# Start-up query and key remainders moved into a PSUM bank, first feed-forward weight correction split by column half, and start-up and tail steps retimed

A Trainium2 kernel in raw Bass, reviewed for correctness before it was run.

## The reference

~~~python
import numpy as np
import jax
import jax.numpy as jnp
def _softmax(x, axis=-1):
    return jax.nn.softmax(x, axis=axis)
def _gelu(x):
    return jax.nn.gelu(x, approximate=True)
def _silu(x):
    return jax.nn.silu(x)
def _sigmoid(x):
    return jax.nn.sigmoid(x)
def _layernorm(x, axis=-1, eps=1e-05):
    m = jnp.mean(x, axis=axis, keepdims=True)
    v = jnp.var(x, axis=axis, keepdims=True)
    return (x - m) / jnp.sqrt(v + eps)
def _scatter_add(tgt, idx, src, axis=0):
    return tgt.at[idx].add(src)
def _segment_sum(src, seg, n):
    return jax.ops.segment_sum(src, seg, n)
kernel_name = 'mk_cond_seq_d2_seqx_r4_0ed798'
def setup_inputs(seed: int=0):
    np.random.seed(seed)
    _w = jnp.asarray
    def _rec_inputs():
        import jax
        import jax.numpy as jnp
        _rk = jax.random.key(seed)
        x = -0.000125 + 0.9999 * jax.random.normal(jax.random.fold_in(_rk, 1), (8, 512, 256), jnp.float32)
        _lenS = 512 - jax.random.randint(jax.random.fold_in(_rk, 7), (8,), 0, max(1, 512 // 4) + 1, jnp.int32)
        _lenS2 = 512 - jax.random.randint(jax.random.fold_in(_rk, 8), (8,), 0, max(1, 512 // 4) + 1, jnp.int32)
        itok_B_0_15 = jax.random.randint(jax.random.fold_in(_rk, 11), (8,), 0, 16, jnp.int32)
        itok_B_34_63 = jax.random.randint(jax.random.fold_in(_rk, 13), (8,), 34, 64, jnp.int32)
        fside_Bx16xSxS_0 = -1.47943e-05 + 1.00017 * jax.random.normal(jax.random.fold_in(_rk, 14), (8, 16, 512, 512), jnp.float32)
        _validS = jnp.arange(512)[None, :] < _lenS[:, None]
        _validS2 = jnp.arange(512)[None, :] < _lenS2[:, None]
        _causal = jnp.tril(jnp.ones((512, 512), dtype=bool))
        mask_Bx1xSxS_bk0 = jnp.logical_not(jnp.broadcast_to(_validS[:, None, None, :], (8, 1, 512, 512)))
        return (x, itok_B_0_15, itok_B_34_63, fside_Bx16xSxS_0, mask_Bx1xSxS_bk0)
    x, itok_B_0_15, itok_B_34_63, fside_Bx16xSxS_0, mask_Bx1xSxS_bk0 = _rec_inputs()
    def _L0_cond_setup():
        import jax, jax.numpy as jnp
        import numpy as np
        B, S, D = (32, 256, 256)
        A = 64
        E = 16
        LN_EPS = 1e-05
        key = jax.random.key(seed)
        ks = jax.random.split(key, 10)
        s = lambda fan_in: 1.0 / np.sqrt(fan_in)
        return {'hidden_states': jax.random.normal(ks[0], (B, S, D), dtype=jnp.float32), 'domain_id': jax.random.randint(ks[1], (B,), 0, E, dtype=jnp.int64), 'down_W': jax.random.uniform(ks[2], (A, D), jnp.float32, -s(D), s(D)), 'down_b': jax.random.uniform(ks[3], (A,), jnp.float32, -s(D), s(D)), 'up_W': jax.random.uniform(ks[4], (D, A), jnp.float32, -s(A), s(A)), 'up_b': jax.random.uniform(ks[5], (D,), jnp.float32, -s(A), s(A)), 'expert_W': jax.random.uniform(ks[6], (E, A, A), jnp.float32, -s(A), s(A)), 'expert_b': jax.random.uniform(ks[7], (E, A), jnp.float32, -s(A), s(A)), 'domain_emb': jax.random.normal(ks[8], (E, A), dtype=jnp.float32), 'ln_gamma': jnp.ones((D,), jnp.float32), 'ln_beta': jnp.zeros((D,), jnp.float32)}
    _L0_cond_all = _L0_cond_setup()
    _L0_cond_in = {k: v for k, v in _L0_cond_all.items() if k in ('down_W', 'down_b', 'up_W', 'up_b', 'expert_W', 'expert_b', 'domain_emb', 'ln_gamma', 'ln_beta')}
    del _L0_cond_all
    def _L1_cond_setup():
        import jax, jax.numpy as jnp
        import numpy as np
        import math
        D_MODEL = 256
        N_HEAD = 16
        HEAD_DIM = D_MODEL // N_HEAD
        D_FF = 1024
        NUM_STEPS = 100.0
        RESCALE = 4000.0
        EPS = 1e-05
        def _sin_emb(t):
            half = D_MODEL // 2
            x = t.astype(jnp.float32) / NUM_STEPS * RESCALE
            freqs = jnp.exp(jnp.arange(half, dtype=jnp.float32) * (-math.log(10000.0) / (half - 1)))
            e = x[:, None] * freqs[None, :]
            return jnp.concatenate([jnp.sin(e), jnp.cos(e)], axis=-1)
        def _ln(x):
            m = jnp.mean(x, axis=-1, keepdims=True)
            v = jnp.var(x, axis=-1, keepdims=True)
            return (x - m) / jnp.sqrt(v + EPS)
        def _gelu2(x):
            return x * jax.nn.sigmoid(1.702 * x)
        key = jax.random.key(seed)
        ks = jax.random.split(key, 24)
        B, S, D, F = (4, 128, D_MODEL, D_FF)
        std = 0.02
        inp = {'src': jax.random.normal(ks[0], (B, S, D), dtype=jnp.float32), 'src_mask': jax.random.randint(ks[1], (B, 1, S, S), 0, 2).astype(bool), 'timestep': jax.random.randint(ks[2], (B,), 0, 100, dtype=jnp.int32), 'attention_bias': jax.random.normal(ks[3], (B, N_HEAD, S, S), dtype=jnp.float32), 'W_ada': jax.random.normal(ks[4], (D, 2 * D), dtype=jnp.float32) * std, 'b_ada': jnp.zeros((2 * D,), dtype=jnp.float32), 'Wq': jax.random.normal(ks[5], (D, D), dtype=jnp.float32) * std, 'bq': jnp.zeros((D,), dtype=jnp.float32), 'Wk': jax.random.normal(ks[6], (D, D), dtype=jnp.float32) * std, 'bk': jnp.zeros((D,), dtype=jnp.float32), 'Wv': jax.random.normal(ks[7], (D, D), dtype=jnp.float32) * std, 'bv': jnp.zeros((D,), dtype=jnp.float32), 'Wo': jax.random.normal(ks[8], (D, D), dtype=jnp.float32) * std, 'bo': jnp.zeros((D,), dtype=jnp.float32), 'W1': jax.random.normal(ks[9], (D, F), dtype=jnp.float32) * std, 'b1': jnp.zeros((F,), dtype=jnp.float32), 'W2': jax.random.normal(ks[10], (F, D), dtype=jnp.float32) * std, 'b2': jnp.zeros((D,), dtype=jnp.float32), 'g2': jnp.ones((D,), dtype=jnp.float32), 'beta2': jnp.zeros((D,), dtype=jnp.float32)}
        return inp
    _L1_cond_all = _L1_cond_setup()
    _L1_cond_in = {k: v for k, v in _L1_cond_all.items() if k in ('W_ada', 'b_ada', 'Wq', 'bq', 'Wk', 'bk', 'Wv', 'bv', 'Wo', 'bo', 'W1', 'b1', 'W2', 'b2', 'g2', 'beta2')}
    del _L1_cond_all
    return {'x': x, 'itok_B_0_15': itok_B_0_15, 'itok_B_34_63': itok_B_34_63, 'fside_Bx16xSxS_0': fside_Bx16xSxS_0, 'mask_Bx1xSxS_bk0': mask_Bx1xSxS_bk0, 'L0_cond_down_W': _L0_cond_in['down_W'], 'L0_cond_down_b': _L0_cond_in['down_b'], 'L0_cond_up_W': _L0_cond_in['up_W'], 'L0_cond_up_b': _L0_cond_in['up_b'], 'L0_cond_expert_W': _L0_cond_in['expert_W'], 'L0_cond_expert_b': _L0_cond_in['expert_b'], 'L0_cond_domain_emb': _L0_cond_in['domain_emb'], 'L0_cond_ln_gamma': _L0_cond_in['ln_gamma'], 'L0_cond_ln_beta': _L0_cond_in['ln_beta'], 'L1_cond_W_ada': _L1_cond_in['W_ada'], 'L1_cond_b_ada': _L1_cond_in['b_ada'], 'L1_cond_Wq': _L1_cond_in['Wq'], 'L1_cond_bq': _L1_cond_in['bq'], 'L1_cond_Wk': _L1_cond_in['Wk'], 'L1_cond_bk': _L1_cond_in['bk'], 'L1_cond_Wv': _L1_cond_in['Wv'], 'L1_cond_bv': _L1_cond_in['bv'], 'L1_cond_Wo': _L1_cond_in['Wo'], 'L1_cond_bo': _L1_cond_in['bo'], 'L1_cond_W1': _L1_cond_in['W1'], 'L1_cond_b1': _L1_cond_in['b1'], 'L1_cond_W2': _L1_cond_in['W2'], 'L1_cond_b2': _L1_cond_in['b2'], 'L1_cond_g2': _L1_cond_in['g2'], 'L1_cond_beta2': _L1_cond_in['beta2']}
def reference(x, itok_B_0_15, itok_B_34_63, fside_Bx16xSxS_0, mask_Bx1xSxS_bk0, L0_cond_down_W, L0_cond_down_b, L0_cond_up_W, L0_cond_up_b, L0_cond_expert_W, L0_cond_expert_b, L0_cond_domain_emb, L0_cond_ln_gamma, L0_cond_ln_beta, L1_cond_W_ada, L1_cond_b_ada, L1_cond_Wq, L1_cond_bq, L1_cond_Wk, L1_cond_bk, L1_cond_Wv, L1_cond_bv, L1_cond_Wo, L1_cond_bo, L1_cond_W1, L1_cond_b1, L1_cond_W2, L1_cond_b2, L1_cond_g2, L1_cond_beta2):
    import jax
    import jax.numpy as jnp
    def _L0_cond_ref(hidden_states, domain_id, down_W, down_b, up_W, up_b, expert_W, expert_b, domain_emb, ln_gamma, ln_beta):
        import jax, jax.numpy as jnp
        import numpy as np
        B, S, D = (32, 256, 256)
        A = 64
        E = 16
        LN_EPS = 1e-05
        residual = hidden_states
        hidden = jnp.einsum('bsd,ad->bsa', hidden_states, down_W) + down_b
        hidden = jax.nn.gelu(hidden, approximate=False)
        valid = (domain_id >= 0) & (domain_id < E)
        idx = jnp.clip(domain_id, 0, E - 1)
        Wsel = expert_W[idx]
        bsel = expert_b[idx]
        expert_out = jnp.einsum('bsa,boa->bso', hidden, Wsel) + bsel[:, None, :]
        domain_output = jnp.where(valid[:, None, None], expert_out, hidden)
        hidden = domain_output + domain_emb[idx][:, None, :]
        hidden = jnp.einsum('bsa,da->bsd', hidden, up_W) + up_b
        x = hidden + residual
        mu = jnp.mean(x, axis=-1, keepdims=True)
        var = jnp.mean(jnp.square(x - mu), axis=-1, keepdims=True)
        return (x - mu) * jax.lax.rsqrt(var + LN_EPS) * ln_gamma + ln_beta
    def _L1_cond_ref(src, src_mask, timestep, attention_bias, W_ada, b_ada, Wq, bq, Wk, bk, Wv, bv, Wo, bo, W1, b1, W2, b2, g2, beta2):
        import jax, jax.numpy as jnp
        import numpy as np
        import math
        D_MODEL = 256
        N_HEAD = 16
        HEAD_DIM = D_MODEL // N_HEAD
        D_FF = 1024
        NUM_STEPS = 100.0
        RESCALE = 4000.0
        EPS = 1e-05
        def _sin_emb(t):
            half = D_MODEL // 2
            x = t.astype(jnp.float32) / NUM_STEPS * RESCALE
            freqs = jnp.exp(jnp.arange(half, dtype=jnp.float32) * (-math.log(10000.0) / (half - 1)))
            e = x[:, None] * freqs[None, :]
            return jnp.concatenate([jnp.sin(e), jnp.cos(e)], axis=-1)
        def _ln(x):
            m = jnp.mean(x, axis=-1, keepdims=True)
            v = jnp.var(x, axis=-1, keepdims=True)
            return (x - m) / jnp.sqrt(v + EPS)
        def _gelu2(x):
            return x * jax.nn.sigmoid(1.702 * x)
        B, S, D = src.shape
        emb = jax.nn.silu(_sin_emb(timestep)) @ W_ada + b_ada
        scale, shift = jnp.split(emb[:, None, :], 2, axis=-1)
        x = _ln(src) * (1.0 + scale) + shift
        q = (x @ Wq + bq).reshape(B, S, N_HEAD, HEAD_DIM).transpose(0, 2, 1, 3)
        k = (x @ Wk + bk).reshape(B, S, N_HEAD, HEAD_DIM).transpose(0, 2, 1, 3)
        v = (x @ Wv + bv).reshape(B, S, N_HEAD, HEAD_DIM).transpose(0, 2, 1, 3)
        scores = jnp.einsum('bhqd,bhkd->bhqk', q / math.sqrt(HEAD_DIM), k)
        scores = scores + attention_bias
        scores = jnp.where(src_mask, -jnp.inf, scores.astype(jnp.float32))
        probs = jax.nn.softmax(scores, axis=-1).astype(v.dtype)
        ctx = jnp.einsum('bhqk,bhkd->bhqd', probs, v)
        ctx = ctx.transpose(0, 2, 1, 3).reshape(B, S, D)
        x = x + (ctx @ Wo + bo)
        h = _ln(x) * g2 + beta2
        ff = _gelu2(h @ W1 + b1) @ W2 + b2
        return x + ff
    x = _L0_cond_ref(x, itok_B_0_15, L0_cond_down_W, L0_cond_down_b, L0_cond_up_W, L0_cond_up_b, L0_cond_expert_W, L0_cond_expert_b, L0_cond_domain_emb, L0_cond_ln_gamma, L0_cond_ln_beta)
    x = _L1_cond_ref(x, mask_Bx1xSxS_bk0, itok_B_34_63, fside_Bx16xSxS_0, L1_cond_W_ada, L1_cond_b_ada, L1_cond_Wq, L1_cond_bq, L1_cond_Wk, L1_cond_bk, L1_cond_Wv, L1_cond_bv, L1_cond_Wo, L1_cond_bo, L1_cond_W1, L1_cond_b1, L1_cond_W2, L1_cond_b2, L1_cond_g2, L1_cond_beta2)
    return x
_drawn_inputs = setup_inputs
def setup_inputs(seed=0):
    import zlib
    import numpy as np
    out = dict(_drawn_inputs(seed))
    spreads = {'L0_cond_ln_gamma': (1.0, 0.2),
     'L0_cond_ln_beta': (0.0, 0.1),
     'L1_cond_b_ada': (0.0, 0.1),
     'L1_cond_bq': (0.0, 0.8),
     'L1_cond_bk': (0.0, 0.8),
     'L1_cond_bv': (0.0, 0.268),
     'L1_cond_bo': (0.0, 0.1),
     'L1_cond_b1': (0.0, 0.1),
     'L1_cond_b2': (0.0, 0.1),
     'L1_cond_g2': (1.0, 0.6),
     'L1_cond_beta2': (0.0, 0.684)}
    factors = {'fside_Bx16xSxS_0': 8.0, 'L0_cond_down_b': 8.0, 'L1_cond_Wq': 8.0, 'L1_cond_Wk': 8.0}
    for name, (base, spread) in spreads.items():
        noise = np.random.default_rng([zlib.crc32(name.encode()), seed]).standard_normal(out[name].shape)
        drawn = base * np.exp(spread * noise) if base else spread * noise
        out[name] = jnp.asarray(drawn.astype(out[name].dtype))
    for name, factor in factors.items():
        out[name] = (out[name] * factor).astype(out[name].dtype)
    return out
~~~

## The kernel before

This version passed the check below.

Parts that the change does not touch are left out, as marked.

~~~python
from contextlib import ExitStack
import numpy as np
import concourse.bass as bass
from concourse import mybir
F32 = mybir.dt.float32
BF16 = mybir.dt.bfloat16
I32 = mybir.dt.int32
U8 = mybir.dt.uint8
ALU = mybir.AluOpType
ACT = mybir.ActivationFunctionType
P = 128
B, S, D = 8, 512, 256
H, HD = 16, 16
A, E = 64, 16
F = 1024
EPS = 1e-5
CH = 256
NCH = B * S // CH
CT = D // P
FT = F // P
GH = 4
NG = H // GH
TI = 2 * H
TG = 2 * GH
KT = S // P
LAG = 3
PARTS = dict(q=(0, 1, 2, 0, 1, 2, 0, 1), k=(1, 2, 0, 2, 0, 1, 0, 1))
NB = 8
XR = 4
MASKED = 1e30
BIG = 3.0e38
K_SLOTS = 5
DVE_MOVES = (9, 11, 12, 14, 16, 18, 21, 24, 25, 26, 28)
LAST_DVE_MOVES = DVE_MOVES + (30,)
RUNS = [(0, 3, 1), (48, 3, 2), (96, 2, 0)]
PE_AT = dict(up=0.3, v=(1.0, 2.0), q=(8.6, 10.0), xt1=13.0, k=(15.6, 16.3), down=21.6,
             pv=(13.6, 21.6, 29.6, 5.6), spread=(22.3, 6.3))
ACT_AT = dict(q=(11.0, 12.3), widen=(18.3, 2.3), spread=(23.6, 7.0), k=(17.0, 18.0), xT1=14.0, gelu=26.6)
DVE_AT = dict(x1=1.6, st0=2.3, mv0=2.6, v=3.0, n1=4.0, n2=6.3, st1=7.0, mv1=7.6, m1=8.3, m2=10.6, q=(11.6, 13.0),
              k=(17.6, 18.6), recip=(17.6, 1.6), ctx=(24.6, 8.6))
SP_AT = dict(tail=1.0, x=3.0, q=13.6, stack=(17.0, 19.0, 26.0), mask=12.0, mod=12.3, xt=27.0, k=19.6,
             keys=(20.3, 22.0, 27.0))
POOL_AT = dict(rs0=6, rs1=8, xs=10, mask=16, rs2=16)
MID = dict(wo=(21.0, 21.6), x2=22.6, st2=23.6, mv2=24.3, copy=25.0, hn=27.0, ht=28.6)
FIRST_AT = dict(k_hi=3.6, rest=(1.3, 5.0), mid=(2.3, 6.6), low=(3.3, 7.6))
EXPERTS_AT = dict(turn=9.6, spread=11.6, fold=(15.0, 20.0, 25.0), copy=(17.0, 22.3, 27.3))
DVE_FIRST = dict(x1=4.6, st0=5.0, mv0=5.3, n1=6.6, n2=8.0, st1=8.6, mv1=9.0, m1=9.6, m2=10.6)
FFN = dict(hT=30.0, w1=(3.0, 4.0, 8.0, 9.0, 13.0, 13.6, 17.6, 18.3), tanh=(5.0, 9.6, 14.3, 19.0),
           gate=(6.0, 10.3, 15.3, 19.6), w2=(19.0, 20.0, 23.6, 24.6, 25.6, 26.0, 27.0, 28.0), out=29.6, store=31.0)
W1_AT = dict(sums=(8.0, 9.0, 10.0, 15.0, 15.6, 16.6), scale=(18.6, 20.3), lift=(21.0, 22.0))
GATE = 1.702 / 2
LAST = NCH
VEC = {"bq": 0, "bk": 2, "g2": 4, "beta2": 6, "b1": 8, "down_b": 16, "freq": 17}
TWO_PI = 2 * np.pi
C1 = 6.28125
C2 = float(np.round((TWO_PI - C1) * 2**21) / 2**21)
C3 = float(TWO_PI - C1 - C2)
MAGIC = 1.5 * 2.0**23
PI_IN = 3.1415925
def stages(i):
    return dict(attn=0 <= i < NCH, prev=1 <= i <= NCH, nxt=0 <= i + 1 < NCH, pre=0 <= i + 2 < NCH,
                qv=0 <= i + 1 < NCH, down=i % 2 == 1 and 0 <= i + 3 < NCH)
def mid_at(m):
    at = MID
    if m == NCH - 2:
        at = dict(wo=(10.0, 10.3), x2=11.6, st2=12.3, mv2=13.3, copy=14.0, hn=16.0, ht=17.3)
    if m == NCH - 1:
        at = dict(wo=(9.6, 10.0), x2=10.3, st2=10.6, mv2=11.0, copy=11.3, hn=12.0, ht=12.3)
    return absolute(at, m + 1)
def ffn_at(f):
    at, i = dict(FFN, hT=FFN["hT"] - TI), f + 2
    if f == NCH - 3:
        at = dict(at, w1=(0.3, 1.0, 2.0, 3.0, 5.0, 5.3, 10.6, 11.0), tanh=(2.3, 4.3, 7.0, 12.3),
                  gate=(3.3, 5.3, 8.0, 13.3), w2=(5.6, 8.0, 12.0, 15.3, 16.0, 16.6, 17.0, 18.0), out=19.3, store=20.0)
    if f == NCH - 2:
# ... lines 76 to 109 left out
def build(nc, x, x_t, t_tok, e_tok, bias, mask, downT, upT, up_b, experts, gamma, beta,
# ... lines 111 to 116 left out
    def dram(name, shape, dt):
        return nc.dram_tensor(name, shape, dt, kind="Internal").ap()
# ... lines 119 to 123 left out
    with ExitStack() as ctx:
        def sb(name, shape, dt=F32):
            return ctx.enter_context(nc.sbuf_tensor(name, shape, dt))
        def ps(name):
            return ctx.enter_context(nc.psum_tensor(name, [P, 512], F32))
        def sem(name):
            return ctx.enter_context(nc.semaphore(name))
# ... lines 131 to 210 left out
        tp = [ps("tp0"), ps("tp1")]
        pv = ps("pv")
        la, lb, lc = ps("la"), ps("lb"), ps("lc")
        def norm_bank(a):
            return sc[0] if a == 1 else la
        def q_bank(c):
            return tp[0] if c == 0 else lb
        def v_bank(c):
            return lc if c == 0 else lb
        def k_bank(c):
            return sc[1] if c == 1 else lb
        def early_bank(what, m):
            return {("k0", 0): tp[0], ("k1", 0): pv, ("q0", 0): tp[1],
                    ("k0", 1): la, ("k1", 1): pv, ("q0", 1): tp[0]}[what, m]
        k_first = ctxn[:, :, :].rearrange("p c t -> p (c t)")
        q_first = rin
        q_picked = pt1[:, 0:GH * CH].rearrange("p (h t) -> p h t", h=GH)
        k_rest = hT
        def rows_out(a):
            return {0: outb[:, :].rearrange("p (j n) -> p j n", j=2), 1: hn}.get(a, xm)
        def w1_bank(f, p):
            banks = {NCH - 1: (lc, sc[0], sc[1], tp[0]), NCH - 2: (lc, lb, lc, lb), NCH - 3: (lc, lb, lc, lc)}
            return banks.get(f, (lc, lc, lc, lc))[p]
        def w2_rows(f, j):
            return pv[:, 0:D] if f == NCH - 1 and j == 1 else la[:, j * D:(j + 1) * D]
        def w1_fix_bank(half):
            return (lc, la)[half]
        def inverse_bank(ri):
            return sc[0] if ri == 2 * NCH - 1 else pv
        def tanh_of(f, p):
            return mask_f[:, p % 2, :] if f == NCH - 1 else th[:, :]
        names = """
            vec_in down_in ada_in up_in norm_in k_w_in q_w_in v_w_in b2_in wo_in w1_in w2_in expert0_in experts_in
            idx_ready setup_act setup_chain eff0 eff emb_sum emb_ready emb_out turned0 turned spread0
            spread fold_sum folded scaled w1_parts p_w1_sums a_w1_scaled d_w1 mask_in mask_ready masked
            sc_ready smax probs pt_ready copied_v copied_a pv_done x_in x1_in xt_in p_down
            a_gelu p_up d_x1 d_mv0 g_rs0 mod_in d_mv1 g_rs1 d_xm p_xt1 a_xt1 p_q p_k a_q0 a_q1 a_k0 a_k1
            d_qr d_kr d_q d_k p_v d_v g_xs q_out pre_chain mid_chain pool_chain
            d_recip a_wide p_rin a_rin d_ctx p_wo d_x2 a_x2 d_mv2 g_rs2 d_hn p_ht a_hT g_x2 p_w1 a_th d_act
            p_w2 d_out p_w2_half d_out_half out_half_out out_out eff_parts mod0_in zeros gated fold1_sum folded1 xt_second_in v_zero modt_sum modt_ready half_p half_hi half_rest half_mid half_lo k0_first k1_first q0_first q0_picked of_head""".split()
        s = {n: sem(n) for n in names}
        bias_in = [sem(f"bias_in{n}") for n in range(NB)]
# ... lines 253 to 258 left out
        def _(sp):
# ... lines 260 to 283 left out
            def store_early_keys(c, m):
                if m == 0:
                    sp.wait_ge(s["half_lo"], 2)
                else:
                    sp.wait_ge(s["d_k"], c + 1)
                cols = slice(m * CH, (m + 1) * CH)
                sp.dma_start(k_d[c, m, 0:3].rearrange("n p t -> p n t"), kb[c][:, :, cols]).then_inc(k_out[c % 2][m], 16)
                sp.dma_start(k_d[c, m, 3:5].rearrange("n p t -> p n t"), kb[c][:, 0:2, cols]).then_inc(k_out[c % 2][m], 16)
            def load_queries(i, g):
                wait(sp, s["sc_ready"], TI * (i - 1) + TG * (g + 1))
# ... lines 294 to 354 left out
            for n in (slice(0, 2), slice(2, 3)):
                sp.dma_start(q_d[0, 1, n].rearrange("n p t -> p n t"), qb[:, n, CH:2 * CH]).then_inc(s["q_out"], 16)
            load_mod(1)
            store_early_keys(1, 1)
# ... lines 359 to 364 left out
            load("b2_in", [(b2_r[:, :], b2.to_broadcast([P, D]))])
            sp.wait_ge(s["half_lo"], 1)
            sp.dma_start(q_d[0, 0].rearrange("n p t -> p n t"), qb[:, :, 0:CH]).then_inc(q0_out, 16)
            store_early_keys(0, 0)
            store_early_keys(1, 0)
            load_queries(0, 2)
            load_keys(0, 2)
            load_bias(NB + 2)
            def body(i, attn, prev, nxt, pre, qv, down):
                a, c = i + 2, i + 1
                AT = SP_AT
                def steps(t, at):
                    n = H * i + int(t) // 2 + 5
                    if t % 2 == 0 and NB + 3 <= n < NCH * H:
                        load_bias(n)
                    if i == 0 and t == 14.0:
                        load("w1_in", [(w1_s[:, :, :], w1.rearrange("(c p) n -> p c n", p=P))])
                    if i == 1 and t == 4.0:
                        load("w2_in", [(w2_s[:, :, :], w2.rearrange("(c p) n -> p c n", p=P))])
                    if i == 0 and t == 19.6:
                        load_keys(0, 0)
                    if attn and t == (13.0 if i == 0 else AT["tail"]):
                        load_queries(i, NG - 1)
                        if i % 2 == 0:
                            load_keys(i // 2, NG - 1)
                    if pre and a + 1 < NCH and t == AT["x"]:
                        load_x(a + 1)
                    if qv and t == AT["q"]:
                        store_queries(c)
                    if nxt and t in AT["stack"]:
                        load_queries(i + 1, AT["stack"].index(t))
                    if nxt and t == AT["mask"]:
                        load_mask(i + 1)
# ... lines 398 to 403 left out
                    if nxt and i % 2 == 1 and t in AT["keys"]:
                        load_keys((i + 1) // 2, AT["keys"].index(t))
                    for f in range(max(0, i - 2), min(i, NCH)):
                        when = ffn_at(f)
# ... lines 408 to 425 left out
        def _(pool):
            count = [0]
            def link(ins):
                count[0] += 1
                ins.then_inc(s["pool_chain"], 1)
                pool.wait_ge(s["pool_chain"], count[0])
            link(pool.memset(down_w[:, :, A:P], 0.0))
# ... lines 433 to 437 left out
            def mask_head(i, hh):
# ... lines 439 to 441 left out
                tile = bias_s[:, n % NB, :, :]
                pool.tensor_tensor(tile, mask_f[:, :, :], tile, ALU.subtract).then_inc(s["masked"], 1)
            def mask_half(hh, j):
                pool.wait_ge(bias_in[hh], 16)
                pool.wait_ge(s["mask_ready"], 1)
                tile = bias_s[:, hh, j, :]
                pool.tensor_tensor(tile, mask_f[:, j, :], tile, ALU.subtract).then_inc(s["masked"], 1)
            def convert_mask(i):
                pool.wait_ge(s["mask_in"], 16 * (i + 1))
# ... lines 451 to 482 left out
            ok, bad = sm[:, 2, 0:B], sm[:, 3, 0:B]
            def effective(b0, b1, part):
                n = b1 - b0
                okb = ok[0:A, b0:b1].unsqueeze(2).to_broadcast([A, n, A + 1])
# ... lines 487 to 518 left out
            def body(i, attn, prev, nxt, pre, qv, down):
                a, m = i + 2, i - 1
                AT = POOL_AT
# ... lines 522 to 545 left out
        def _(pe):
# ... lines 547 to 648 left out
            def fold_expert(b, bank, j):
                return pe.matmul(bank[0:A + 1, j * D:(j + 1) * D], ew_t0[:, b, :] if b < 2 else ew_t[:, b - 2, :], up_w, start=True, stop=True)
            def keep_busy(times):
                for n in range(times):
                    pe.matmul(lb[:, 0:2 * P], th[:, 0:P], th[:, 2 * P:4 * P], start=True, stop=True)
            pe.wait_ge(s["zeros"], 1)
            keep_busy(9)
            pe.wait_ge(s["vec_in"], 64)
            pe.wait_ge(s["down_in"], 32)
            adapter_down(0, 0)
            adapter_down(0, 1)
            put_rows(0)
            keep_busy(3)
            pe.wait_ge(s["eff0"], 1)
            turn_experts(0, 2, pv, "turned0")
            pe.wait_ge(s["up_in"], 32)
            pe.wait_ge(s["spread0"], 1)
            fold_expert(0, tp[1], 0).then_inc(s["fold_sum"], 1)
            pe.wait_ge(s["folded"], 1)
            adapter_up(0)
            fold_expert(1, sc[1], 0).then_inc(s["fold1_sum"], 1)
            put_rows(1)
            adapter_up(1)
            embedding()
            adapter_down(1, 0)
            adapter_down(1, 1)
            keep_busy(7)
            turn_modulation()
            turn_rows(0)
            turn_rows(1)
            early_parts(0)
            early_parts(1)
            def body(i, attn, prev, nxt, pre, qv, down):
                a, c = i + 2, i + 1
                AT = PE_AT
                def norm_steps(t):
# ... lines 685 to 692 left out
                    if qv and t in AT["q"]:
                        if t == AT["q"][0]:
                            pe.wait_ge(s["d_v"], 1 if i == 0 else c + 1)
                        queries(c, AT["q"].index(t))
                    if i == 0 and t == EXPERTS_AT["turn"]:
                        pe.wait_ge(s["eff"], 2)
                        pe.wait_ge(s["d_v"], 2)
                        turn_experts(2, B, lc, "turned")
                    if i == 0 and t in EXPERTS_AT["fold"]:
                        fold_late(EXPERTS_AT["fold"].index(t))
                    if i == 0 and t == 3.0:
                        pe.wait_ge(s["d_q"], 1)
                    if i == 0 and t in (4.0, 5.0):
                        if t == 4.0:
                            pe.wait_ge(s["v_w_in"], 48)
                            pe.wait_ge(s["d_k"], 2)
                        values(1, int(t) - 4)
                    if i == 0 and t in (6.0, 6.6):
                        values(0, (6.0, 6.6).index(t))
                    if qv and i > 0 and t in AT["v"]:
                        if t == AT["v"][0]:
                            pe.wait_ge(s["a_xt1"], c + 1)
                            pe.wait_ge(s["d_k"], c + 1)
                            pe.wait_ge(s["d_v"], c)
                            wait(pe, s["a_hT"], i - 1)
                        values(c, AT["v"].index(t))
                    if pre and t in AT["k"]:
                        if t == AT["k"][0]:
                            pe.wait_ge(s["a_xt1"], a + 1)
                            pe.wait_ge(s["d_q"], c + 1)
                        keys(a, AT["k"].index(t))
                    if pre and t == AT["xt1"]:
                        turn_rows(a)
                def shift_sums(half, piece):
                    cols = slice(half * 512, (half + 1) * 512)
                    if piece > 0:
                        last = pe.matmul(w1_fix_bank(half)[:, :], shift_w[:, piece - 1, :], w1_s[:, piece - 1, cols],
                                         start=False, stop=(piece == CT))
                        if piece == CT:
                            last.then_inc(s["p_w1_sums"], 1)
                        return
                    if half == 0:
# ... lines 735 to 876 left out
        def _(act):
# ... lines 878 to 885 left out
            def copy_rows(a):
# ... lines 887 to 897 left out
                act.copy(xT1[a % 2][:, :, :].rearrange("p c n -> p (c n)"), norm_bank(a)[:, :]
                         ).then_inc(s["a_xt1"], 1)
            def queries(c, part):
                if part == 0:
                    act.wait_ge(s["p_q"], c + 1)
# ... lines 903 to 909 left out
                else:
                    act.wait_ge(s["d_qr"], c + 1)
                    act.copy(qb[:, 1, :], q_bank(c)[:, :]).then_inc(s["a_q1"], 1)
            def keys(c, part):
                if part == 0:
                    act.wait_ge(s["p_k"], c + 1)
# ... lines 916 to 922 left out
                else:
                    act.wait_ge(s["d_kr"], c + 1)
                    act.copy(kb[c % 2][:, 1, :], k_bank(c)[:, :]).then_inc(s["a_k1"], 1)
            def early_part(what, part):
                bank = early_bank(what, 1)[:, 0:CH]
                dst = (qb if what == "q0" else kb[int(what[1])])[:, part, CH:2 * CH]
                u = ("k0", "k1").index(what) + 1 if what != "q0" else 1
                if part == 0 and what == "q0":
                    act.wait_ge(s["p_q"], 1)
                    act.activation(dst, bank, ACT.Identity, bias=nbq[:, 1:2]).then_inc(s["a_q0"], 1)
                elif part == 0:
                    act.wait_ge(s["p_k"], u)
                    act.activation(dst, bank, ACT.Identity, bias=vec[:, VEC["bk"] + 1:VEC["bk"] + 2]
                                   ).then_inc(s["a_k0"], 1)
                elif what == "q0":
                    act.wait_ge(s["d_qr"], 1)
                    act.copy(dst, bank).then_inc(s["a_q1"], 1)
                else:
                    act.wait_ge(s["d_kr"], u)
                    act.copy(dst, bank).then_inc(s["a_k1"], 1)
            def first_part(u, part):
                if part == 0 and u == 2:
                    act.wait_ge(s["k1_first"], 1)
                if part == 1:
                    act.wait_ge(s["half_rest"], u)
                if u == 1:
                    ins = act.copy(qb[:, part, 0:CH], q_first[:, :])
                else:
                    src = k_rest if part else k_first.rearrange("p (c t) -> p c t", c=2)
                    for c in range(2):
                        ins = act.copy(kb[c][:, part, 0:CH], src[:, c, :])
                ins.then_inc(s["half_mid" if part else "half_hi"], 1)
            def load(sem_name, pairs):
                for dst, src in pairs:
                    act.dma_start(dst, src).then_inc(s[sem_name], 16)
            act.wait_ge(s["pool_chain"], 1)
            for b in range(2):
                act.copy(v_all[b][:, :, :], down_w[:, 0, A:A + 1].unsqueeze(2).to_broadcast(
                    [P, KT, HD + 2 * HD * H])).then_inc(s["v_zero"], 1)
            act.wait_ge(s["vec_in"], 64)
            load("norm_in", [(gamma_r[:, :], gamma.to_broadcast([P, D])), (beta_r[:, :], beta.to_broadcast([P, D]))])
            rows = ident[:, :].rearrange("p (d e) -> p e d", e=8)
            for h in range(GH):
                ins = act.activation(rwide[:, 0, HD * h:HD * h + HD], rows[:, h, :], ACT.Identity,
                                     accum_out=of_head[:, h:h + 1])
            ins.then_inc(s["of_head"], 1)
            load("k_w_in", [(wk_s[:, :, :], wk.rearrange("(c p) n -> p c n", p=P))])
            load("q_w_in", [(wq_s[:, :, :], wq.rearrange("(c p) n -> p c n", p=P))])
# ... lines 971 to 973 left out
            act.wait_ge(s["setup_act"], 1)
            act.activation(sm[:, 13, :], sm[:, 12, :], ACT.Exp, scale=-1.0).then_inc(s["setup_act"], 1)
            load("v_w_in", [(wv_s[:, :, :], wv.rearrange("(c p) n -> p c n", p=P)),
                            (bo_r[:, :], bo.to_broadcast([P, D])), (bv_r[:, :], bv.to_broadcast([P, D]))])
# ... lines 978 to 980 left out
            for ft in range(FT):
                ins = act.activation(b1_diag[:, ft, :], ident[:, :], ACT.Identity,
                                     scale=vec[:, VEC["b1"] + ft:VEC["b1"] + ft + 1])
            ins.then_inc(s["w1_parts"], 1)
            act.wait_ge(s["fold1_sum"], 1)
            act.copy(fold[:, 1, :], sc[1][0:A + 1, 0:D]).then_inc(s["folded1"], 1)
            adapter_gelu(1)
            act.wait_ge(s["q_w_in"], 16)
            wqf = wq_s[:, :, :].rearrange("p c n -> p (c n)")
            act.activation(wqf, wqf, ACT.Identity, scale=-0.25).then_inc(s["scaled"], 1)
            act.activation(sm[:, 13, :], sm[:, 12, :], ACT.Exp, scale=-1.0)
            act.wait_ge(s["modt_sum"], 1)
            act.copy(mod_t, lb[:, 0:4 * B]).then_inc(s["modt_ready"], 1)
            copy_rows(0)
            copy_rows(1)
# ... lines 996 to 1009 left out
            def body(i, attn, prev, nxt, pre, qv, down):
                a, c = i + 2, i + 1
                AT = ACT_AT
# ... lines 1013 to 1021 left out
                def ffn_steps(f, at):
# ... lines 1023 to 1028 left out
                    if at in when["tanh"]:
                        p = when["tanh"].index(at)
                        act.wait_ge(s["p_w1"], 4 * f + p + 1)
                        wait(act, s["d_act"], 4 * f + p - (1 if f == NCH - 1 else 0))
                        act.activation(tanh_of(f, p), w1_bank(f, p)[:, :], ACT.Tanh, scale=GATE
                                       ).then_inc(s["a_th"], 1)
                def mid_steps(m, at):
                    if at == mid_at(m)["copy"]:
                        act.wait_ge(s["d_mv2"], m + 1)
                        wait(act, s["d_out"], m - 1)
                        act.copy(x2s[m % 2][:, :], lb[:, :]).then_inc(s["a_x2"], 1)
                def steps(t, at):
                    norm_steps(t)
                    if i == 0 and t == EXPERTS_AT["spread"]:
                        act.wait_ge(s["turned"], 1)
                        act.copy(ew_t[0:A, :, 0:A], lc[0:A, 2 * A:B * A].rearrange("p (b o) -> p b o", o=A)
                                 ).then_inc(s["spread"], 1)
                    if i == 0 and t in FIRST_AT["mid"]:
                        first_part(FIRST_AT["mid"].index(t) + 1, 1)
                    if i == 0 and t == FIRST_AT["k_hi"]:
                        first_part(2, 0)
                    if i == 1 and t in W1_AT["scale"]:
                        ct = W1_AT["scale"].index(t)
                        act.wait_ge(s["p_w1_sums"], 2)
                        act.activation(w1_s[:, ct, :], w1_s[:, ct, :], ACT.Identity,
                                       scale=vec[:, VEC["g2"] + ct:VEC["g2"] + ct + 1]).then_inc(s["a_w1_scaled"], 1)
                    for f in range(max(0, i - 2), min(i, NCH)):
                        ffn_steps(f, at)
                    if i > 0:
                        mid_steps(i - 1, at)
                    for r in range(2):
                        if (prev if r else attn) and t == AT["widen"][r]:
                            ri = 2 * (i - r) + r
                            act.wait_ge(s["d_recip"], ri + 1)
                            wait(act, s["p_rin"], ri)
                            act.copy(rwide[:, :, :].rearrange("p j (h d) -> p j h d", d=HD),
                                     rinv[:, :, :].unsqueeze(3).to_broadcast([P, 2, 8, HD])).then_inc(s["a_wide"], 1)
                        if (prev if r else attn) and t == (4.3 if i == NCH else AT["spread"][r]):
                            ri = 2 * (i - r) + r
                            act.wait_ge(s["p_rin"], ri + 1)
                            wait(act, s["d_ctx"], ri)
                            act.copy(rin[:, :], inverse_bank(ri)[:, CH:2 * CH]).then_inc(s["a_rin"], 1)
                def soften(t):
                    hh, j = t // 2, t % 2
# ... lines 1073 to 1075 left out
                    tile = bias_s[:, (H * i + hh) % NB, j, :]
                    act.activation(tile, tile, ACT.Exp, bias=mx[:, t:t + 1], scale=-1.0,
                                   accum_out=sums[:, j, head_of(hh):head_of(hh) + 1]).then_inc(s["probs"], 1)
                def move(n):
                    act.wait_ge(s["pt_ready"], n + 1)
                    wait(act, s["pv_done"], n // TG - 1)
                    act.copy(pT[n // TG % 2][:, n // 2 % GH, :, (n % 2) * P:(n % 2 + 1) * P],
                             tp[n % 2][:, :].rearrange("p (k q) -> p k q", k=KT)).then_inc(s["copied_a"], 1)
                for t in range(TI):
# ... lines 1085 to 1089 left out
        def _(dve):
            counts = dict(setup_chain=0, pre_chain=0, mid_chain=0)
            def step(chain, ins):
                counts[chain] += 1
                ins.then_inc(s[chain], 1)
            def after(chain):
                wait(dve, s[chain], counts[chain])
            def su(ins):
                step("setup_chain", ins)
                after("setup_chain")
# ... lines 1100 to 1214 left out
            def normalize_again(a):
# ... lines 1216 to 1221 left out
                last.then_inc(s["d_xm"], 1)
            def query_parts(c, part):
                bank = q_bank(c)
                if part == 0:
# ... lines 1226 to 1231 left out
                else:
                    dve.wait_ge(s["a_q1"], c + 1)
                    dve.tensor_tensor(qb[:, 2, :], bank[:, :], qb[:, 1, :], ALU.subtract).then_inc(s["d_q"], 1)
            def key_parts(c, part):
                bank, b = k_bank(c), kb[c % 2]
                if part == 0:
# ... lines 1238 to 1244 left out
                else:
                    dve.wait_ge(s["a_k1"], c + 1)
                    dve.tensor_tensor(b[:, 2, :], bank[:, :], b[:, 1, :], ALU.subtract).then_inc(s["d_k"], 1)
            def early_rest(what):
                bank, u = early_bank(what, 1)[:, 0:CH], 2 if what == "k1" else 1
                hi = (qb if what == "q0" else kb[int(what[1])])[:, 0, CH:2 * CH]
                bias = nbq[:, 1:2] if what == "q0" else vec[:, VEC["bk"] + 1:VEC["bk"] + 2]
                dve.wait_ge(s["a_q0" if what == "q0" else "a_k0"], u)
                dve.scalar_tensor_tensor(out=bank, in0=bank, scalar=bias, in1=hi, op0=ALU.add, op1=ALU.subtract
                                         ).then_inc(s["d_qr" if what == "q0" else "d_kr"], 1)
            def early_low(what):
                bank, u = early_bank(what, 1)[:, 0:CH], 2 if what == "k1" else 1
                b = qb if what == "q0" else kb[int(what[1])]
                dve.wait_ge(s["a_q1" if what == "q0" else "a_k1"], u)
                dve.tensor_tensor(b[:, 2, CH:2 * CH], bank, b[:, 1, CH:2 * CH], ALU.subtract
                                  ).then_inc(s["d_q" if what == "q0" else "d_k"], 1)
            def pick_head(h):
                dve.tensor_scalar(q_picked[:, h, :], early_bank("q0", 0)[:, 0:CH], nbq[:, 0:1], of_head[:, h:h + 1],
                                  ALU.add, ALU.mult).then_inc(s["q0_picked"], 1)
            def first_rest(u):
                dve.wait_ge(s["half_hi"], u)
                if u == 1:
                    ins = dve.tensor_tensor(q_first[:, :], q_first[:, :], qb[:, 0, 0:CH], ALU.subtract)
                else:
                    for c in range(2):
                        ins = dve.tensor_tensor(k_rest[:, c, :], k_first[:, c * CH:(c + 1) * CH], kb[c][:, 0, 0:CH],
                                                ALU.subtract)
                ins.then_inc(s["half_rest"], 1)
            def first_low(u):
                dve.wait_ge(s["half_mid"], u)
                if u == 1:
                    ins = dve.tensor_tensor(qb[:, 2, 0:CH], q_first[:, :], qb[:, 1, 0:CH], ALU.subtract)
                else:
                    for c in range(2):
                        ins = dve.tensor_tensor(kb[c][:, 2, 0:CH], k_rest[:, c, :], kb[c][:, 1, 0:CH], ALU.subtract)
                ins.then_inc(s["half_lo"], 1)
            def values(c):
                b = c // 2
                dve.wait_ge(s["p_v"], c + 1 if c > 1 else 2 - c)
                wait(dve, s["pv_done"], 2 * NG * (b - 1))
                if c in (1, 2):
                    dve.wait_ge(s["v_zero"], b + 1)
                dst = v_all[b % 2][:, 2 * (c % 2):2 * (c % 2) + 2, HD:].rearrange("p j (h e) -> p j h e", e=2 * HD)
                dve.tensor_tensor(dst[:, :, :, 0:HD],
# ... lines 1289 to 1292 left out
            su(dve.memset(h2[A:A + 1, :], 1.0))
            for part in (ew_t0, ew_t):
                su(dve.memset(part[A:A + 1, :, 0:A], 0.0))
                su(dve.memset(part[A:A + 1, :, A:A + 1], 1.0))
            dve.wait_ge(s["vec_in"], 64)
            indices()
# ... lines 1299 to 1338 left out
            def body(i, attn, prev, nxt, pre, qv, down):
                a, c = i + 2, i + 1
                AT = dict(DVE_AT, **DVE_FIRST) if i == 0 else DVE_AT
# ... lines 1342 to 1382 left out
                def mid_steps(m, at):
# ... lines 1384 to 1394 left out
                    if at == when["hn"]:
                        dve.wait_ge(s["g_rs2"], m + 1)
                        dve.wait_ge(s["a_x2"], m + 1)
                        wait(dve, s["p_ht"], m)
                        for j in range(2):
                            last = dve.tensor_scalar(hn[:, j, :], lb[:, j * D:(j + 1) * D], mv2[:, j, 0:1],
                                                     rs2[:, j:j + 1], ALU.subtract, ALU.mult)
                        last.then_inc(s["d_hn"], 1)
                def w1_steps(t):
                    if t in W1_AT["lift"]:
                        half = W1_AT["lift"].index(t)
                        cols = slice(half * 512, (half + 1) * 512)
                        dve.wait_ge(s["p_w1_sums"], half + 1)
                        dve.wait_ge(s["a_w1_scaled"], 2)
                        for ct in range(CT):
                            last = dve.scalar_tensor_tensor(out=w1_s[:, ct, cols], in0=w1_fix_bank(half)[:, :],
                                                            scalar=1.0 / D, in1=w1_s[:, ct, cols], op0=ALU.mult,
                                                            op1=ALU.add)
                        last.then_inc(s["d_w1"], 1)
                def ffn_steps(f, at):
                    when = ffn_at(f)
                    if at in when["gate"]:
                        p = when["gate"].index(at)
                        dve.wait_ge(s["a_th"], 4 * f + p + 1)
                        wait(dve, s["p_w2"], f)
                        dve.scalar_tensor_tensor(out=act_s[:, 2 * p:2 * p + 2, :].rearrange("p c n -> p (c n)"),
                                                 in0=tanh_of(f, p), scalar=1.0, in1=w1_bank(f, p)[:, :], op0=ALU.add,
                                                 op1=ALU.mult).then_inc(s["d_act"], 1)
                    if f == NCH - 1 and at in (when["half"], when["out"]):
                        j = 0 if at == when["half"] else 1
                        if j == 0:
                            dve.wait_ge(s["p_w2_half"], 1)
                            dve.wait_ge(s["g_x2"], f + 1)
                            dve.wait_ge(s["out_out"], 16 * f)
                        else:
                            dve.wait_ge(s["p_w2"], f + 1)
                        cols = slice(j * D, (j + 1) * D)
                        dve.scalar_tensor_tensor(out=outb[:, cols], in0=w2_rows(f, j), scalar=0.5,
                                                 in1=x2s[f % 2][:, cols], op0=ALU.mult, op1=ALU.add
# ... lines 1434 to 1440 left out
                def invert_sums(r):
                    ri = 2 * (i - r) + r
                    dve.wait_ge(s["probs"], TI * (i - r) + (TI // 2) * (r + 1))
                    wait(dve, s["a_wide"], ri)
                    dve.reciprocal(rinv[:, :, :], sums[:, :, 8 * r:8 * r + 8]).then_inc(s["d_recip"], 1)
                def divide(r):
                    ri = 2 * (i - r) + r
                    dve.wait_ge(s["pv_done"], 2 * ri + 2)
                    dve.wait_ge(s["a_rin"], ri + 1)
                    wait(dve, s["p_wo"], i - r)
                    dve.tensor_tensor(ctxn[:, r, :], pv[:, 0:CH], rin[:, :], ALU.mult).then_inc(s["d_ctx"], 1)
                def steps(t, at):
                    norm_steps(t)
                    if i == 1:
                        w1_steps(t)
                    for r in range(2):
                        if (prev if r else attn) and t == AT["recip"][r]:
                            invert_sums(r)
                        if (prev if r else attn) and t == AT["ctx"][r]:
                            divide(r)
                    if i > 0:
                        mid_steps(i - 1, at)
                    for f in range(max(0, i - 2), min(i, NCH)):
                        ffn_steps(f, at)
                def find_max(t):
                    n = H * i + t // 2
                    dve.wait_ge(s["sc_ready"], TI * i + t + 1)
                    dve.wait_ge(s["masked"], t + 1 if n < NB else n + NB + 1)
                    apart(dve)
                    tile = bias_s[:, n % NB, t % 2, :]
                    dve.tensor_tensor_reduce(out=tile, in0=sc[t % 2][:, :], in1=tile, scale=1.0, scalar=BIG,
                                             op0=ALU.add, op1=ALU.min, accum_out=mx[:, t:t + 1]
                                             ).then_inc(s["smax"], 1)
# ... lines 1474 to 1483 left out
def kernel(**inputs):
# ... lines 1485 to 1529 left out
    for name, a in arrays.items():
        a = np.ascontiguousarray(a)
        feed[f"in_{name}"] = a
        aps[name] = nc.dram_tensor(f"in_{name}", a.shape, mybir.dt.from_np(a.dtype), kind="ExternalInput").ap()
    out = nc.dram_tensor("out_rows", (B * S, D), F32, kind="ExternalOutput").ap()
# ... lines 1535 to 1538 left out
~~~

## The change

The change shortens the start and the tail of the fused kernel. The remainders of the first query and key splits now live in the idle `pv` bank instead of `rin` and `hT`, and TensorE waits for them before its first attention product. The in-place correction of `w1_s` runs per column half, so the first half can be scaled and lifted while the second half's sums are still to come. The `w1` and key loads swap order, a few filler matmuls keep TensorE busy, and the last reciprocal and widening run earlier.

~~~diff
--- before.py
+++ after.py
@@ -46,9 +46,9 @@
 EXPERTS_AT = dict(turn=9.6, spread=11.6, fold=(15.0, 20.0, 25.0), copy=(17.0, 22.3, 27.3))
 DVE_FIRST = dict(x1=4.6, st0=5.0, mv0=5.3, n1=6.6, n2=8.0, st1=8.6, mv1=9.0, m1=9.6, m2=10.6)
 FFN = dict(hT=30.0, w1=(3.0, 4.0, 8.0, 9.0, 13.0, 13.6, 17.6, 18.3), tanh=(5.0, 9.6, 14.3, 19.0),
            gate=(6.0, 10.3, 15.3, 19.6), w2=(19.0, 20.0, 23.6, 24.6, 25.6, 26.0, 27.0, 28.0), out=29.6, store=31.0)
-W1_AT = dict(sums=(8.0, 9.0, 10.0, 15.0, 15.6, 16.6), scale=(18.6, 20.3), lift=(21.0, 22.0))
+W1_AT = dict(sums=(8.0, 9.0, 10.0, 15.6, 17.0, 18.0), scale=(11.6, 12.6, 19.6, 20.3), lift=(14.0, 21.6))
 GATE = 1.702 / 2
 LAST = NCH
 VEC = {"bq": 0, "bk": 2, "g2": 4, "beta2": 6, "b1": 8, "down_b": 16, "freq": 17}
 TWO_PI = 2 * np.pi
@@ -224,9 +224,10 @@
                     ("k0", 1): la, ("k1", 1): pv, ("q0", 1): tp[0]}[what, m]
         k_first = ctxn[:, :, :].rearrange("p c t -> p (c t)")
         q_first = rin
         q_picked = pt1[:, 0:GH * CH].rearrange("p (h t) -> p h t", h=GH)
-        k_rest = hT
+        k_rest = pv[:, :].rearrange("p (c t) -> p c t", c=CT)
+        q_rest = pv[:, 0:CH]
         def rows_out(a):
             return {0: outb[:, :].rearrange("p (j n) -> p j n", j=2), 1: hn}.get(a, xm)
         def w1_bank(f, p):
             banks = {NCH - 1: (lc, sc[0], sc[1], tp[0]), NCH - 2: (lc, lb, lc, lb), NCH - 3: (lc, lb, lc, lc)}
@@ -376,13 +377,13 @@
                 def steps(t, at):
                     n = H * i + int(t) // 2 + 5
                     if t % 2 == 0 and NB + 3 <= n < NCH * H:
                         load_bias(n)
-                    if i == 0 and t == 14.0:
+                    if i == 0 and t == 22.0:
                         load("w1_in", [(w1_s[:, :, :], w1.rearrange("(c p) n -> p c n", p=P))])
                     if i == 1 and t == 4.0:
                         load("w2_in", [(w2_s[:, :, :], w2.rearrange("(c p) n -> p c n", p=P))])
-                    if i == 0 and t == 19.6:
+                    if i == 0 and t == 10.0:
                         load_keys(0, 0)
                     if attn and t == (13.0 if i == 0 else AT["tail"]):
                         load_queries(i, NG - 1)
                         if i % 2 == 0:
@@ -657,14 +658,16 @@
             pe.wait_ge(s["down_in"], 32)
             adapter_down(0, 0)
             adapter_down(0, 1)
             put_rows(0)
-            keep_busy(3)
+            keep_busy(5)
             pe.wait_ge(s["eff0"], 1)
             turn_experts(0, 2, pv, "turned0")
+            keep_busy(1)
             pe.wait_ge(s["up_in"], 32)
             pe.wait_ge(s["spread0"], 1)
             fold_expert(0, tp[1], 0).then_inc(s["fold_sum"], 1)
+            keep_busy(1)
             pe.wait_ge(s["folded"], 1)
             adapter_up(0)
             fold_expert(1, sc[1], 0).then_inc(s["fold1_sum"], 1)
             put_rows(1)
@@ -701,8 +704,10 @@
                     if i == 0 and t in EXPERTS_AT["fold"]:
                         fold_late(EXPERTS_AT["fold"].index(t))
                     if i == 0 and t == 3.0:
                         pe.wait_ge(s["d_q"], 1)
+                    if i == 0 and t == PE_AT["pv"][0]:
+                        pe.wait_ge(s["half_lo"], 2)
                     if i == 0 and t in (4.0, 5.0):
                         if t == 4.0:
                             pe.wait_ge(s["v_w_in"], 48)
                             pe.wait_ge(s["d_k"], 2)
@@ -945,9 +950,9 @@
                     act.wait_ge(s["k1_first"], 1)
                 if part == 1:
                     act.wait_ge(s["half_rest"], u)
                 if u == 1:
-                    ins = act.copy(qb[:, part, 0:CH], q_first[:, :])
+                    ins = act.copy(qb[:, part, 0:CH], q_rest if part else q_first[:, :])
                 else:
                     src = k_rest if part else k_first.rearrange("p (c t) -> p c t", c=2)
                     for c in range(2):
                         ins = act.copy(kb[c][:, part, 0:CH], src[:, c, :])
@@ -1047,18 +1052,19 @@
                         first_part(FIRST_AT["mid"].index(t) + 1, 1)
                     if i == 0 and t == FIRST_AT["k_hi"]:
                         first_part(2, 0)
                     if i == 1 and t in W1_AT["scale"]:
-                        ct = W1_AT["scale"].index(t)
-                        act.wait_ge(s["p_w1_sums"], 2)
-                        act.activation(w1_s[:, ct, :], w1_s[:, ct, :], ACT.Identity,
+                        half, ct = divmod(W1_AT["scale"].index(t), CT)
+                        act.wait_ge(s["p_w1_sums"], half + 1)
+                        cols = slice(half * 512, (half + 1) * 512)
+                        act.activation(w1_s[:, ct, cols], w1_s[:, ct, cols], ACT.Identity,
                                        scale=vec[:, VEC["g2"] + ct:VEC["g2"] + ct + 1]).then_inc(s["a_w1_scaled"], 1)
                     for f in range(max(0, i - 2), min(i, NCH)):
                         ffn_steps(f, at)
                     if i > 0:
                         mid_steps(i - 1, at)
                     for r in range(2):
-                        if (prev if r else attn) and t == AT["widen"][r]:
+                        if (prev if r else attn) and t == (1.6 if i == NCH else AT["widen"][r]):
                             ri = 2 * (i - r) + r
                             act.wait_ge(s["d_recip"], ri + 1)
                             wait(act, s["p_rin"], ri)
                             act.copy(rwide[:, :, :].rearrange("p j (h d) -> p j h d", d=HD),
@@ -1263,18 +1269,18 @@
                                   ALU.add, ALU.mult).then_inc(s["q0_picked"], 1)
             def first_rest(u):
                 dve.wait_ge(s["half_hi"], u)
                 if u == 1:
-                    ins = dve.tensor_tensor(q_first[:, :], q_first[:, :], qb[:, 0, 0:CH], ALU.subtract)
+                    ins = dve.tensor_tensor(q_rest, q_first[:, :], qb[:, 0, 0:CH], ALU.subtract)
                 else:
                     for c in range(2):
                         ins = dve.tensor_tensor(k_rest[:, c, :], k_first[:, c * CH:(c + 1) * CH], kb[c][:, 0, 0:CH],
                                                 ALU.subtract)
                 ins.then_inc(s["half_rest"], 1)
             def first_low(u):
                 dve.wait_ge(s["half_mid"], u)
                 if u == 1:
-                    ins = dve.tensor_tensor(qb[:, 2, 0:CH], q_first[:, :], qb[:, 1, 0:CH], ALU.subtract)
+                    ins = dve.tensor_tensor(qb[:, 2, 0:CH], q_rest, qb[:, 1, 0:CH], ALU.subtract)
                 else:
                     for c in range(2):
                         ins = dve.tensor_tensor(kb[c][:, 2, 0:CH], k_rest[:, c, :], kb[c][:, 1, 0:CH], ALU.subtract)
                 ins.then_inc(s["half_lo"], 1)
@@ -1404,9 +1410,9 @@
                     if t in W1_AT["lift"]:
                         half = W1_AT["lift"].index(t)
                         cols = slice(half * 512, (half + 1) * 512)
                         dve.wait_ge(s["p_w1_sums"], half + 1)
-                        dve.wait_ge(s["a_w1_scaled"], 2)
+                        dve.wait_ge(s["a_w1_scaled"], CT * (half + 1))
                         for ct in range(CT):
                             last = dve.scalar_tensor_tensor(out=w1_s[:, ct, cols], in0=w1_fix_bank(half)[:, :],
                                                             scalar=1.0 / D, in1=w1_s[:, ct, cols], op0=ALU.mult,
                                                             op1=ALU.add)
@@ -1453,9 +1459,9 @@
                     norm_steps(t)
                     if i == 1:
                         w1_steps(t)
                     for r in range(2):
-                        if (prev if r else attn) and t == AT["recip"][r]:
+                        if (prev if r else attn) and t == (1.3 if i == NCH else AT["recip"][r]):
                             invert_sums(r)
                         if (prev if r else attn) and t == AT["ctx"][r]:
                             divide(r)
                     if i > 0:
~~~

## The check

The check is the build for the chip, then a run in the instruction-level simulator with its race detector on. The run must end, and the outputs must be finite and agree with the reference within bounds. The ways it can end:

A. it passes
B. a data race: two accesses to the same memory (SBUF, PSUM or DRAM) that nothing orders, a PSUM bank conflict among them
C. a semaphore race: a wait that different increments can meet, or an increment or clear that is not ordered with a wait and can change what the wait sees
D. deadlock or hang: instructions wait on each other for ever, whether the build finds the cycle, the simulator stops, or the run times out
E. NaN or inf turns up in an output or on the way
F. wrong values: finite, but they differ from the reference by more than the check allows
G. a read of memory that was never written or still holds another tile's data, or an access out of bounds
H. the build refuses the kernel: no space, an operand or instruction that the hardware rules do not allow, or a check of the builder such as low-precision accumulation
I. the chip stops the program with an error

## The review, before the run

**`pv` as `k_rest` and `q_rest`, the riskiest part.**
- Its last start-up use is the `("k1", 1)` early bank. `early_low("k1")` on VectorE waits `a_k1 >= 2`, which itself follows ScalarE's and TensorE's use of the bank. `first_rest(1)` comes later on VectorE at t=1.3. The hidden code must place `early_low` first, and SP's `store_early_keys(1, 1)` ahead of the `half_lo` wait agrees with that.
- The chain is: `first_rest(1)` writes columns 0:256, ScalarE reads after `half_rest >= 1`, and `first_low(1)` reads after `half_mid >= 1`.
- `first_rest(2)` at 5.0 overwrites the whole bank. ScalarE's read is covered by `half_mid >= 1`, and VectorE's own read comes earlier in its queue.
- ScalarE reads again after `half_rest >= 2`, and `first_low(2)` after `half_mid >= 2`. No two engines are in the bank together.
- The next TensorE write is the first `pv` group at 13.6 in trip 0, now behind `pe.wait_ge(s["half_lo"], 2)`. The inverse spread comes at 22.3; the 5.6 and 6.3 steps need `prev`, false in trip 0.
- The wait sits in `norm_steps`. It protects only if TensorE's `steps` calls that before the product, as ScalarE's and VectorE's do. This line is not shown and deserves the least trust.
- No cycle: `half_lo` reaches 2 from steps at or before 7.6, and none needs TensorE beyond 13.6.
- Operands are legal: fp32 PSUM outputs, at most one PSUM input per VectorE instruction, and 2 x 256 fp32 fills exactly one 2 KiB bank. The Trainium skill's page "PSUM — Partial Sum Buffer" allows both engines this access. Each `first_rest` writes the columns that are read after it, so no NaN is read.
- `q_first` is no longer changed in place. ScalarE's first overwrite of `rin` at 23.6 follows its own `half_rest >= 1` wait, which covers VectorE's read.

**W1 correction.**
- `a_w1_scaled` now gets four increments. The lifts wait `CT * (half + 1)`, that is 2 and 4, and ScalarE issues half 0 first.
- `p_w1_sums` reaches 1 after step 10.0 and 2 after 18.0. The scales at 11.6, 12.6 and 19.6, 20.3 wait 1 and 2.
- The half 0 scale and lift touch columns 0:512. The later half 1 sums read columns 512:1024, still unscaled, so values match the old order.
- `lc` is held from 8.0 to 14.0 instead of 21.0. `la` is held from 15.6 to 21.6 instead of 15.0 to 22.0. Both windows lie inside the old ones, so later writers stay ordered. The transpose in `la` at 13.0 and its copy at 14.0 remain before 15.6.
- The cross-engine waits always point to an earlier step. Six `sums` entries and four `scale` entries fit their index arithmetic.

**Loads.**
- `w1_in` at trip 0, t=22.0 still precedes its use at trip 1, t=8.0.
- `load_keys(0, 0)` at 10.0 follows the early key stores. Trip 0's first group uses `q_picked` and `k_first`, so that stack should be free. A hidden alias or a completion semaphore shared between groups would break this, but buffers look per group.

**Fillers.** `keep_busy` writes `lb` and reads the zeroed `th`. Existing fillers stand before and after the new ones, and the visible TensorE work between uses other banks, `pv`, `tp[1]`, `sc[1]` and the row banks among them. `lb` is read for real only after `turn_modulation`.

**Tail.** At trip `NCH`, `invert_sums(1)` at 1.3 needs `probs >= 512`, the last of them produced in trip 15, and `a_wide >= 31`. The widening at 1.6 needs `d_recip >= 32` and `p_rin >= 31`. Only the `r = 1` branch is active. No wait turns backwards.

**Numerics.** The same fp32 subtractions and the same split parts are produced in a different memory.

Chances: A 80, B 9, C 2, D 3, E 1, F 2, G 1, H 1, I 1.

Forecast: A

## The result

The version failed with a data race.

~~~text
RaceCondition: Single-core race (core 0)
WRITE(pv) without proper synchronization with prior op READ(pv) which is DVE instruction #84, but this WRITE is only synchronized with DVE instructions through #80.
Prior Instruction I-13022 : DVE TensorTensor wait:S[a_k1]>=2 out=[dt.bfloat16@kb1_set+1280:[[1536, 128], [1, 256]]] in=[dt.float32@pv_set:[[512, 128], [1, 256]], dt.bfloat16@kb1_set+768:[[1536, 128], [1, 256]]] op=AluOpType.subtract  update:S[d_k]++1
Current Instruction I-13028 : DVE TensorTensor wait:S[half_hi]>=1 out=[dt.float32@pv_set:[[512, 128], [1, 256]]] in=[dt.float32@rin_set:[[256, 128], [1, 256]], dt.bfloat16@qb_set:[[1536, 128], [1, 256]]] op=AluOpType.subtract  update:S[half_rest]++1
~~~

## The repair

A later version passed the same check. Against the failing version:

~~~diff
--- before.py
+++ after.py
@@ -1264,18 +1264,22 @@
                 dve.wait_ge(s["a_q1" if what == "q0" else "a_k1"], u)
                 dve.tensor_tensor(b[:, 2, CH:2 * CH], bank, b[:, 1, CH:2 * CH], ALU.subtract
                                   ).then_inc(s["d_q" if what == "q0" else "d_k"], 1)
             def pick_head(h):
                 dve.tensor_scalar(q_picked[:, h, :], early_bank("q0", 0)[:, 0:CH], nbq[:, 0:1], of_head[:, h:h + 1],
                                   ALU.add, ALU.mult).then_inc(s["q0_picked"], 1)
             def first_rest(u):
                 dve.wait_ge(s["half_hi"], u)
                 if u == 1:
+                    dve.wait_ge(s["d_k"], 2)
+                else:
+                    dve.wait_ge(s["half_lo"], 1)
+                if u == 1:
                     ins = dve.tensor_tensor(q_rest, q_first[:, :], qb[:, 0, 0:CH], ALU.subtract)
                 else:
                     for c in range(2):
                         ins = dve.tensor_tensor(k_rest[:, c, :], k_first[:, c * CH:(c + 1) * CH], kb[c][:, 0, 0:CH],
                                                 ALU.subtract)
                 ins.then_inc(s["half_rest"], 1)
             def first_low(u):
                 dve.wait_ge(s["half_mid"], u)
                 if u == 1:
~~~

## Why

**The fault.** The change gives bank `pv` a new use while the old use is still open on the same engine. `early_bank` places `("k1", 1)` in `pv`. `early_low("k1")` therefore reads `pv[:, 0:CH]` and signals `d_k`. That is I-13022 in the message: it waits `a_k1>=2`, reads 256 columns of `pv` and updates `d_k`.

The new line `q_rest = pv[:, 0:CH]` makes `first_rest(1)` write the same 256 columns. That is I-13028: output `pv`, inputs `rin` and `qb`, update `half_rest`. Its only wait of its own is `dve.wait_ge(s["half_hi"], u)` with `u` = 1.

`half_hi` is raised by ScalarE in `first_part(1, 0)`, after it copies `q_first` into `qb`. Nothing printed there waits for `d_k`. `early_low("k1")` is the last printed VectorE step with that bank before the new write, and it signals its own completion on `d_k`.

**How the message comes about.** Both instructions run on VectorE, the read first. For this pair the detector did not take VectorE's queue order as ordering. It asked for a semaphore path from the completion of the read to the start of the write. By that measure the write is ordered after VectorE instructions through #80, and the read is #84. Which wait carries the order up to #80 is not visible.

The version before had no such pair. There `first_rest(1)` wrote `q_first` (`rin`) in place, and `k_rest` was `hT`. These steps did not write `pv`.

**The repair.** For `u == 1` it adds `dve.wait_ge(s["d_k"], 2)`. By the `u` values in `early_low`, key chunk 1 belongs to the second round (`a_k1 >= 2`), and its signal brings `d_k` to 2. `pe.wait_ge(s["d_k"], 2)` in trip 0 uses the count the same way. VectorE now starts the write only after the read has completed. This adds a real order, so it cures the pair and does not merely silence the check. It cannot close a cycle, since the awaited instruction is earlier in the same queue and does not depend on the write.

The `else` branch adds `dve.wait_ge(s["half_lo"], 1)` for `u == 2`. It covers a second pair of the same form. `first_low(1)` reads `q_rest`, and `first_rest(2)` then overwrites those columns through `k_rest[:, 0, :]`. The write waits for `half_hi >= 2`, which comes from `first_part(2, 0)`. For `u == 2` that step visibly waits only for `k1_first`. The failing run stopped at the first pair, so this one was never reported. Whether it would race without the new wait was not run: VectorE steps between 3.3 and 5.0 are hidden and could order it.

**What has nothing to do with it.** The repair leaves everything else as it was: the half-by-half `W1_AT` work, the swapped loads, the `keep_busy` fillers, the tail steps and TensorE's `half_lo >= 2` wait. With those lines unchanged the repaired version passes.

## On a chip

Nothing shown settles that this pair would do harm on a chip. The Trainium skill's page "VectorE: DVE Perf Modes" reports stale data on trn2 for a same-engine read after a write with no semaphore, but this is a write after a read, for which no measurement is given, and the VectorE queue is strict FIFO. What is certain is that the code gave no completion order between the two.

## The review in hindsight

The review put `pv` first and found the exact pair: `early_low("k1")` reading the bank, then `first_rest(1)` writing it. It closed the suspicion with "`first_rest(1)` comes later on VectorE at t=1.3". It assumed that order in one engine's queue orders two accesses to the same bytes, and never asked which semaphore carries the read's completion to the write.

The same assumption closed the second pair: "VectorE's own read comes earlier in its queue".

The code gave the clue. VectorE's `su` helper signals `setup_chain` and then waits for it on the same engine, and GpSimd's `link` does likewise. In these helpers the kernel does not rely on queue order between dependent instructions. With that rule applied to the pair, the check is short: `early_low("k1")` signals `d_k`, and `first_rest(1)` waits only for `half_hi`, whose printed setter does not wait for `d_k`.

The least trust went to TensorE's `half_lo` wait, which the repaired version keeps unchanged and passes with. The findings on the W1 counts, the loads and the tail stand: all those lines remain in the passing version.

## What to carry to other kernels

When a scratch value moves into a buffer or bank that had an earlier user, list that buffer's last readers and writers, the writing engine's own instructions included. For each one made by a compute instruction of another engine, or of ScalarE, VectorE or GpSimd when the same engine makes the new write, name the wait or explicit drain that carries its completion to the new write; in this run the detector did not accept "earlier in the same queue" on VectorE. When two values share the new place, repeat the check between the last read of the first and the first write of the second.
